# A change to a kernel

A Trainium2 kernel in raw Bass. Each change is traced through the code before it is run; then its result is given, and at the end why.

## The inputs

From the reference program:

~~~python
kernel_name = 'mk_xattn_seq_d1_seqx_r8_836d87'
~~~

The reference program's inputs, by name, type and shape:

~~~text
x: float32 [128, 64, 128]
ctx_1024: float32 [128, 64, 128]
L0_xattn_Wq: float32 [128, 1024]
L0_xattn_Wk: float32 [128, 1024]
L0_xattn_Wv: float32 [128, 1024]
L0_xattn_Wo: float32 [1024, 128]
L0_xattn_bo: float32 [128]
L0_xattn_W1: float32 [128, 512]
L0_xattn_b1: float32 [512]
L0_xattn_W2: float32 [512, 128]
L0_xattn_b2: float32 [128]
~~~

## The kernel

This version passes the check below. Parts that the changes do not touch are left out, as marked.

~~~python
from contextlib import ExitStack
import concourse.bass as bass
from concourse import mybir
FP32 = mybir.dt.float32
FP32R = mybir.dt.float32r
ALU = mybir.AluOpType
ACT = mybir.ActivationFunctionType
AX = mybir.AxisListType
def cross_attention_block(nc, x, context, wq, wk, wv, wo, bo, w1, b1, w2, b2, out):
    sequences, length, dim = x.shape
    inner = wq.shape[1]
    ff = w1.shape[1]
    d_head = 64
    P = 128
    HP = inner // P
    FC = ff // P
    tokens = sequences * length
    PAIRS = tokens // P
    GROUPS = PAIRS // 2
    GT = 2 * P
    HALF = HP // 2
    BANK = 512
    Q = 32
    SCALE = float(d_head) ** -0.5
    ROUNDS = PAIRS // 4
    FT = 4 * P
    FSTEPS = tokens // FT
# ... lines 28 to 31 left out
    with ExitStack() as outer:
        def sb(name, shape, dt=FP32, to=outer):
            return to.enter_context(nc.sbuf_tensor(name, shape, dt))
        def sem(name, to=outer):
            return to.enter_context(nc.semaphore(name))
        bank = [outer.enter_context(nc.psum_tensor(f"bank{n}", [P, BANK], FP32)) for n in range(8)]
        ident = sb("ident", [P, P])
        wq_hi, wq_lo = sb("wq_hi", [P, inner], FP32R), sb("wq_lo", [P, inner], FP32R)
        wk_hi, wk_lo = sb("wk_hi", [P, inner], FP32R), sb("wk_lo", [P, inner], FP32R)
# ... lines 41 to 45 left out
        with ExitStack() as ctx:
            blocks = [[sb(f"{of}_blocks{n}", [P, 2, 4, Q], to=ctx) for n in range(2)] for of in "xc"]
            turned = [[sb(f"{of}_turned{n}", [P, 2, P], to=ctx) for n in range(2)] for of in "xc"]
            xT_hi = [sb(f"xT_hi{n}", [P, GT], FP32R, ctx) for n in range(2)]
            xT_lo = [sb(f"xT_lo{n}", [P, GT], FP32R, ctx) for n in range(2)]
            cT_hi = [sb(f"cT_hi{n}", [P, 2, 3 * length], FP32R, ctx) for n in range(2)]
            cT_lo = [sb(f"cT_lo{n}", [P, 2, 3 * length], FP32R, ctx) for n in range(2)]
            cvo = [sb(f"cvo{n}", [P, 2, HP, dim], to=ctx) for n in range(4)]
            probs = [sb(f"probs{n}", [P, 2 * HP, length], to=ctx) for n in range(2)]
            blocksT = [sb(f"blocksT{n}", [P, 4, Q, 2, HP], to=ctx) for n in range(2)]
            probsT = [sb(f"probsT{n}", [P, 4, Q, 2, HP], to=ctx) for n in range(2)]
            wq_f, wk_f, wv_f = blocksT[0][:, 0:2], blocksT[0][:, 2:4], blocksT[1][:, 0:2]
            wo_f, wvT = blocksT[1][:, 2:4], probsT[0][:, 0:2]
            wq_f, wk_f, wv_f = (w.rearrange("p a b c d -> p (a b c d)") for w in (wq_f, wk_f, wv_f))
            wo_f, wvT = (w.rearrange("p a b c d -> p (a b c d)").rearrange("p (h n) -> p h n", h=HP)
                         for w in (wo_f, wvT))
            top = [sb(f"top{n}", [P, 2 * HP], to=ctx) for n in range(2)]
            total = [sb(f"total{n}", [P, 2 * HP], to=ctx) for n in range(2)]
            inverse = [sb(f"inverse{n}", [P, 2 * HP], to=ctx) for n in range(2)]
            score_bank, proj_bank, out_bank = bank[0:2], bank[2:6], bank[7]
            vo_bank = [bank[0], bank[1], bank[7], bank[6]]
            wq_loaded, wk_loaded = sem("wq_loaded", ctx), sem("wk_loaded", ctx)
            wv_loaded, wo_loaded = sem("wv_loaded", ctx), sem("wo_loaded", ctx)
            w12_loaded, w12_hi = sem("w12_loaded", ctx), sem("w12_hi", ctx)
            w12_ready = sem("w12_ready", ctx)
            biases_loaded = sem("biases_loaded", ctx)
            zeroed, ident_ready = sem("zeroed", ctx), sem("ident_ready", ctx)
            wv_turned, wvT_ready = sem("wv_turned", ctx), sem("wvT_ready", ctx)
            vo_ready = sem("vo_ready", ctx)
            weights_hi = sem("weights_hi", ctx)
            weights_lo = sem("weights_lo", ctx)
            arrived = [[sem(f"{of}_arrived{n}", ctx) for n in range(2)] for of in "xc"]
            x1_loaded = sem("x1_loaded", ctx)
            kT_zeroed = sem("kT_zeroed", ctx)
            inputs_turned = sem("inputs_turned", ctx)
            hi_ready = sem("hi_ready", ctx)
            lo_ready = sem("lo_ready", ctx)
# ... lines 83 to 129 left out
            def steps_without_qk(p):
                return 1 if isinstance(p, int) and p == PAIRS - 1 else 0
            def proj_made(p, n):
                if isinstance(p, int) and p < 0:
                    return 4 * p + 8 + n - 3
                return 8 * p + 8 + n + 1 - 4 * steps_without_qk(p)
            def taken(p, n):
                if isinstance(p, int) and p < 0:
                    return (proj_dve, p + 3) if n == 7 else (proj_act, 3 * p + 6 + n - 3)
                if n % 4 == 3:
                    return proj_dve, 2 * p + 2 + n // 4 + 1 - steps_without_qk(p)
                return proj_act, 6 * p + 6 + (n + 1 if n < 3 else n) - 3 * steps_without_qk(p)
            with nc.Block() as block:
                @block.sync
                def _(sp):
                    def load_blocks(of, t, n):
                        for q in range(4):
                            sp.dma_start(blocks[of][n][q * Q:(q + 1) * Q, :, :, :],
                                         block_rows[of][q][:, bass.ds(t, 2), :, :]).then_inc(arrived[of][n], 16)
                    sp.dma_start(wv_f[:, :], wv).then_inc(wv_loaded, 16)
                    sp.dma_start(wo_f[:, :, :], wo.rearrange("(h p) n -> p h n", p=P)).then_inc(wo_loaded, 16)
                    load_blocks(0, 0, 0)
                    sp.dma_start(wq_f[:, :], wq).then_inc(wq_loaded, 16)
                    load_blocks(1, 0, 0)
                    sp.dma_start(wk_f[:, :], wk).then_inc(wk_loaded, 16)
                    load_blocks(0, 2, 1)
                    load_blocks(1, 2, 1)
                    sp.dma_start(bo_all[:, :], bo.partition_broadcast(P)).then_inc(biases_loaded, 16)
                    with nc.allow_non_contiguous_dma(reason="512 biases, once"):
                        sp.dma_start(b1_col[:, :], b1.rearrange("(c p) -> p c", p=P)).then_inc(biases_loaded, 16)
                        sp.dma_start(b2_col[:, :], b2.rearrange("(p o) -> p o", o=1)).then_inc(biases_loaded, 16)
                    sp.dma_start(w1_f[:, :], w1).then_inc(w12_loaded, 16)
                    sp.dma_start(w2_f[:, :, :], w2.rearrange("(c p) n -> p c n", p=P)).then_inc(w12_loaded, 16)
                    for q in range(4):
                        ts = slice(q * PAIRS // 4, (q + 1) * PAIRS // 4)
                        sp.dma_start(x1[:, ts, :], x_rows[:, ts, :]).then_inc(x1_loaded, 16)
                    def load(i, n):
                        sp.wait_ge(inputs_turned, 4 * i + 2 * n - 2)
                        for of in range(2):
                            load_blocks(of, i * 4 + 2 * n, n)
                    def move(g, n):
                        sp.wait_ge(probs_turned, 4 * g + 4)
                        if not isinstance(g, int) or g > 1:
                            sp.wait_ge(out_ready, 2 * g - 2)
                        for a in range(4):
                            for b in range(4):
                                sp.dma_start(
                                    probsT[n][b * Q:(b + 1) * Q, a, :, :, :].rearrange("p q t h -> p (q t h)"),
                                    blocksT[n][a * Q:(a + 1) * Q, b, :, :, :].rearrange("p q t h -> p (q t h)")
                                ).then_inc(moved[n], 16)
                    load(1, 0)
                    load(1, 1)
                    move(0, 0)
                    with sp.Fori(2, ROUNDS) as i:
                        load(i, 0)
                        move(2 * i - 3, 1)
                        load(i, 1)
                        move(2 * i - 2, 0)
                    move(GROUPS - 3, 1)
                    move(GROUPS - 2, 0)
                    with sp.Fori(0, FSTEPS // 2) as i:
                        for n in range(2):
                            sp.wait_ge(y_ready, 2 * i + n + 1)
                            sp.dma_start(out_rows[:, bass.ds(i * 8 + 4 * n, 4), :],
                                         y[n][:, :, :]).then_inc(stored[n], 16)
                    for n in range(2):
                        sp.wait_ge(stored[n], 16 * (FSTEPS // 2))
                @block.gpsimd
                def _(pool):
                    def add_bias(i, n):
                        at = x1[:, bass.ds(i * 4 + 2 * n, 2), :]
                        nc.gpsimd.tensor_tensor(at, at, bo_all[:, :].unsqueeze(1).broadcast_to([P, 2, dim]),
                                                ALU.add).then_inc(bias_added, 1)
                    def split_inputs(i, n):
                        pool.wait_ge(hi_ready, 4 * i + 2 * n + 1)
                        nc.gpsimd.tensor_tensor(xT_lo[n][:, :], turned[0][n][:, :, :].rearrange("p t n -> p (t n)"),
                                                xT_hi[n][:, :].bitcast(FP32), ALU.subtract).then_inc(lo_ready, 1)
                        pool.wait_ge(hi_ready, 4 * i + 2 * n + 2)
                        nc.gpsimd.tensor_tensor(cT_lo[n][:, :, 0:P], turned[1][n][:, :, :],
                                                cT_hi[n][:, :, 0:P].bitcast(FP32), ALU.subtract)
                        nc.gpsimd.tensor_tensor(cT_lo[n][:, :, P:P + length], turned[1][n][:, :, 0:length],
                                                cT_hi[n][:, :, 0:length].bitcast(FP32),
                                                ALU.subtract).then_inc(lo_ready, 1)
                    def normalise(i, j):
                        p = 4 * i + j
                        for h in range(2):
                            s = slice(h * HP, (h + 1) * HP)
                            v = probs[j % 2][:, s, :]
                            pool.wait_ge(exp_ready, 2 * p + h + 1)
                            pool.wait_ge(inverse_ready, 2 * p + h + 1)
                            nc.gpsimd.tensor_tensor(
                                v, v, inverse[j % 2][:, s].unsqueeze(2).broadcast_to([P, HP, length]),
                                ALU.mult).then_inc(probs_ready, 1)
                    def copy_x1(t, n):
                        pool.wait_ge(x1_turned, t - 1)
                        nc.gpsimd.tensor_copy(x1_in[n][:, :, :], x1[:, bass.ds(t * 4, 4), :]).then_inc(copied, 1)
                    nc.gpsimd.memset(ident[:, :], 0.0).then_inc(zeroed, 1)
                    pool.wait_ge(zeroed, 1)
                    nc.gpsimd.affine_select(out=ident[:, :], in_=ident[:, :], compare_op=ALU.not_equal,
                                            fill=1.0, base=0, pattern=[[-1, P]],
                                            channel_multiplier=1).then_inc(ident_ready, 1)
                    for n in range(2):
                        nc.gpsimd.memset(kT[n][:, :, :, :, :], 0.0).then_inc(kT_zeroed, 1)
                    split_inputs(0, 0)
                    split_inputs(0, 1)
                    pool.wait_ge(biases_loaded, 48)
                    pool.wait_ge(x1_loaded, 64)
                    for n in range(2):
                        add_bias(0, n)
                    with pool.Fori(0, ROUNDS - 1) as i:
                        for j in range(4):
                            if j % 2:
                                split_inputs(i + 1, j // 2)
                            normalise(i, j)
                            if j % 2:
                                add_bias(i + 1, j // 2)
                    for j in range(2):
                        normalise(ROUNDS - 1, j)
                    pool.wait_ge(proj_ready, proj_made(PAIRS - 3, 7))
                    pool.wait_ge(w12_loaded, 32)
                    nc.gpsimd.tensor_copy(w1_hi[:, :], w1_f[:, :]).then_inc(w12_hi, 1)
                    nc.gpsimd.tensor_copy(w2_hi[:, :, :], w2_f[:, :, :]).then_inc(w12_hi, 1)
                    pool.wait_ge(w12_hi, 1)
                    nc.gpsimd.tensor_tensor(w1_lo[:, :], w1_f[:, :], w1_hi[:, :].bitcast(FP32),
                                            ALU.subtract).then_inc(w12_ready, 1)
                    pool.wait_ge(w12_hi, 2)
                    nc.gpsimd.tensor_tensor(w2_lo[:, :, :], w2_f[:, :, :], w2_hi[:, :, :].bitcast(FP32),
                                            ALU.subtract).then_inc(w12_ready, 1)
                    for j in range(2, 4):
                        normalise(ROUNDS - 1, j)
                    pool.wait_ge(out_added, PAIRS)
                    with pool.Fori(0, (FSTEPS - 6) // 2) as i:
                        for n in range(2):
                            copy_x1(2 * i + n + 5, 1 - n)
                @block.tensor
                def _(pe):
                    def first_qk(which):
                        pe.wait_ge(weights_lo, 5 + which)
                        pe.wait_ge(lo_ready, 1 + which)
                        for n in range(4):
                            if which:
                                pe.wait_ge(*taken(-2, 4 + n))
                            make_qk(0, which, n)
                    def make_qk(n, which, bank_no):
                        hi, lo = (wq_hi, wq_lo) if which == 0 else (wk_hi, wk_lo)
                        if which == 0:
                            in_hi, in_lo = xT_hi[n][:, :], xT_lo[n][:, :]
# ... lines 277 to 279 left out
                        for h in range(2):
# ... lines 281 to 285 left out
                            last = nc.tensor.matmul(o, lo[:, cols], in_hi, start=False, stop=True)
                        last.then_inc(proj_ready, 1)
                    def scores(i, j):
                        p, g = 4 * i + j, j // 2
                        for h in range(HP):
# ... lines 291 to 302 left out
                            if h % HALF == HALF - 1:
                                last.then_inc(scores_ready, 1)
                    def make_cvo(i, j):
                        p, g = 4 * i + j, j // 2
                        pe.wait_ge(lo_ready, 4 * i + 2 * g + 2)
                        for n in range(4):
                            odd, hs = n // 2, slice(4 * (n % 2), 4 * (n % 2) + 4)
                            pe.wait_ge(*taken(p - 1, n if steps_without_qk(p) else 4 + n))
                            rows = slice(odd * length, odd * length + P)
                            c_hi, c_lo = cT_hi[g][:, j % 2, rows], cT_lo[g][:, j % 2, rows]
# ... lines 313 to 335 left out
                    def turn_last(t, h):
                        pe.wait_ge(probs_ready, 2 * (PAIRS - 2 + t) + h + 1)
                        pe.wait_ge(*taken(PAIRS - 1, 2 * t + h))
                        for n in range(HALF):
                            at = 2 * (h * HALF + n)
                            last = nc.tensor.transpose(
                                proj_bank[2 * t + h][:, n * P:(n + 1) * P],
                                probs[t][:, at:at + 2, :].rearrange("p s k -> p (s k)"), ident[:, :])
                        last.then_inc(last_turned, 1)
                    def step(i, j, more):
                        p, g = 4 * i + j, j // 2
                        if not isinstance(p, int) or p >= 4:
                            attend(p - 4, j)
                        make_cvo(i, j)
                        scores(i, j)
                        if more or j < 2:
                            for n in range(4):
                                qk_bank(i, j, n)
                    def qk_bank(i, j, n):
                        p, g = 4 * i + j, j // 2
                        pe.wait_ge(lo_ready, 4 * i + 2 * g + 3 + j % 2)
                        pe.wait_ge(*taken(p, n))
                        make_qk((g + 1) % 2, j % 2, n)
                    def turn_x1(t, n, before):
                        if isinstance(t, int):
                            pe.wait_ge(out_added, 4 * t + 4)
                        else:
                            pe.wait_ge(copied, t - 4)
                        if before:
                            pe.wait_ge(x1_lo_ready, t)
                        for s in range(4):
                            src = x1[:, 4 * t + s, :] if isinstance(t, int) else x1_in[n][:, s, :]
                            last = nc.tensor.transpose(in_bank[:, s * P:(s + 1) * P], src, ident[:, :])
                        last.then_inc(x1_turned, 1)
                    def up(t, n, before, chunks=range(FC)):
                        if isinstance(t, int) and t == 0:
# ... lines 372 to 382 left out
                    def down(t, n, before):
# ... lines 384 to 387 left out
                        for c in range(FC):
# ... lines 389 to 392 left out
                            last = nc.tensor.matmul(down_bank[:, :], w2_hi[:, c, :], hidden_lo[n][:, c, :],
                                                    start=False, stop=c == FC - 1)
                        last.then_inc(down_ready, 1)
                    def turn_y(t, n, before):
                        pe.wait_ge(yT_ready, t + 1)
                        if before:
                            pe.wait_ge(y_ready, t)
                        else:
                            pe.wait_ge(out_added, PAIRS)
                        for s in range(4):
                            last = nc.tensor.transpose(back_bank[:, s * P:(s + 1) * P], yT[n][:, s * P:(s + 1) * P],
                                                       ident[:, :])
                        last.then_inc(y_turned, 1)
                    pe.wait_ge(ident_ready, 1)
                    pe.wait_ge(wv_loaded, 16)
                    for h in range(HP):
                        last = nc.tensor.transpose(score_bank[h // 4][:, (h % 4) * P:(h % 4 + 1) * P],
                                                   wv_f[:, h * P:(h + 1) * P], ident[:, :])
                    last.then_inc(wv_turned, 1)
                    pe.wait_ge(wvT_ready, 1)
                    pe.wait_ge(wo_loaded, 16)
                    for odd in range(2):
                        r = slice(odd * d_head, (odd + 1) * d_head)
                        for h in range(HP):
                            last = nc.tensor.matmul(vo_bank[2 * odd + h // 4][:, (h % 4) * P:(h % 4 + 1) * P],
                                                    wvT[r, h, :], wo_f[r, h, :], start=True, stop=True)
                            if h % 4 == 3:
                                last.then_inc(vo_ready, 1)
                    first_qk(0)
                    first_qk(1)
                    pe.wait_ge(kT_zeroed, 2)
                    for j in range(4):
                        step(0, j, True)
                    with pe.Fori(1, ROUNDS - 1) as i:
                        for j in range(4):
                            step(i, j, True)
                    for j in range(4):
                        if j == 3:
                            turn_x1(0, 0, False)
                        step(ROUNDS - 1, j, False)
# ... lines 433 to 477 left out
                def _(act):
                    def round_inputs(of, i, n):
                        act.wait_ge(inputs_turned, 4 * i + 2 * n + 1 + of)
                        t = turned[of][n]
                        if of == 0:
                            nc.scalar.activation(xT_hi[n][:, :], t[:, :, :].rearrange("p t n -> p (t n)"),
                                                 ACT.Copy).then_inc(hi_ready, 1)
                        else:
                            nc.scalar.activation(cT_hi[n][:, :, 0:P], t[:, :, :], ACT.Copy)
                            nc.scalar.activation(cT_hi[n][:, :, P:P + length], t[:, :, 0:length],
                                                 ACT.Copy).then_inc(hi_ready, 1)
                    def take_q(n, bank_no, made):
                        act.wait_ge(proj_ready, made)
                        nc.scalar.activation(qT[n][:, 2 * bank_no:2 * bank_no + 2, :],
                                             proj_bank[bank_no][:, :].rearrange("p (h t) -> p h t", h=2),
                                             ACT.Copy).then_inc(proj_act, 1)
                    def take_k(n, bank_no, made):
                        act.wait_ge(proj_ready, made)
                        k = kT[n][:, 2 * bank_no:2 * bank_no + 2, :, :, :].rearrange("p h t s k -> p (h t) s k")
                        src = proj_bank[bank_no][:, :].rearrange("p (m s k) -> p m s k", s=2, k=length)
                        nc.scalar.activation(k[0:d_head, :, 0:4:3, :], src[0:d_head], ACT.Copy)
                        nc.scalar.activation(k[d_head:P, :, 1:3, :], src[d_head:P],
                                             ACT.Copy).then_inc(proj_act, 1)
                    def exponentials(i, j, h):
                        p = 4 * i + j
                        v = probs[j % 2][:, h * HP:(h + 1) * HP, :]
                        act.wait_ge(shifted, 2 * p + h + 1)
                        nc.scalar.activation(v, v, ACT.Exp, scale=SCALE).then_inc(exp_ready, 1)
                    def take_cvo(i, j, n):
                        p = 4 * i + j
                        act.wait_ge(proj_ready, proj_made(p, n))
                        src = proj_bank[n][:, :].rearrange("p (h n) -> p h n", h=4)
                        odd, hs = n // 2, slice(4 * (n % 2), 4 * (n % 2) + 4)
                        nc.scalar.activation(cvo[j][0:length, odd, hs, :], src[0:length], ACT.Copy)
                        nc.scalar.activation(cvo[j][length:P, 1 - odd, hs, :], src[length:P],
                                             ACT.Copy).then_inc(proj_act, 1)
                    def take_last(t):
                        act.wait_ge(last_turned, 2 * t + 1)
                        nc.scalar.activation(probsT[1][:, :, :, t, 0:HALF].rearrange("p a q h -> p h a q"),
                                             proj_bank[2 * t][:, :].rearrange("p (h a q) -> p h a q", h=HALF, q=Q),
                                             ACT.Copy).then_inc(probsT_act, 1)
                    def step(i, j, more):
                        p, g = 4 * i + j, j // 2
                        for n in range(3):
                            take_cvo(i, j, n)
                        if more and j % 2:
                            act.wait_ge(proj_ready, proj_made(p, 3))
                            for of in range(2):
                                round_inputs(of, i + 1, g)
                        for n in ([4, 0, 5, 1, 6] if j % 2 else [4, 5, 6, 0, 1]):
                            if n < 2:
                                exponentials(i, j, n)
                            elif more or j < 2:
                                (take_k if j % 2 else take_q)((g + 1) % 2, n - 4, proj_made(p, n))
                    def round_x1(t, n):
                        act.wait_ge(x1_turned, t + 1)
                        nc.scalar.activation(x1T_hi[n][:, :], in_bank[:, :], ACT.Copy).then_inc(x1_hi_ready, 1)
                    def gelu(t, n):
                        for c in range(FC):
                            act.wait_ge(up_ready, FC * t + c + 1)
                            nc.scalar.activation(hidden[n][:, c, :], up_bank[c][:, :], ACT.Gelu,
                                                 bias=b1_col[:, c:c + 1]).then_inc(hidden_ready, 1)
                    def add_b2(t, n):
                        act.wait_ge(down_ready, t + 1)
                        nc.scalar.activation(yT[n][:, :], down_bank[:, :], ACT.Identity,
                                             bias=b2_col[:, 0:1]).then_inc(yT_ready, 1)
                    def forward(t, n, before):
                        if before:
                            act.wait_ge(hidden_lo_ready, FC * t - FC)
                        gelu(t, n)
                        round_x1(t + 1, 1 - n)
                        if before:
                            add_b2(t - 1, 1 - n)
                    def round_vo(n):
                        act.wait_ge(vo_ready, n + 1)
                        nc.scalar.activation(vo_hi[:, n // 2, 4 * (n % 2):4 * (n % 2) + 4, :],
                                             vo_bank[n][:, :].rearrange("p (h n) -> p h n", h=4),
                                             ACT.Copy).then_inc(weights_hi, 1)
                    act.wait_ge(wv_turned, 1)
                    for n in range(2):
                        last = nc.scalar.activation(wvT[:, 4 * n:4 * n + 4, :], score_bank[n][:, :].rearrange(
                            "p (h n) -> p h n", h=4), ACT.Copy)
                    last.then_inc(wvT_ready, 1)
                    round_vo(0)
                    round_vo(1)
                    round_inputs(0, 0, 0)
                    round_vo(2)
                    round_vo(3)
                    act.wait_ge(wq_loaded, 16)
                    nc.scalar.activation(wq_hi[:, :], wq_f[:, :], ACT.Copy).then_inc(weights_hi, 1)
                    take_q(0, 0, proj_made(-2, 4))
                    round_inputs(1, 0, 0)
                    take_q(0, 1, proj_made(-2, 5))
                    act.wait_ge(wk_loaded, 16)
                    nc.scalar.activation(wk_hi[:, :], wk_f[:, :], ACT.Copy).then_inc(weights_hi, 1)
                    take_q(0, 2, proj_made(-2, 6))
                    act.wait_ge(kT_zeroed, 2)
                    for n in range(3):
                        take_k(0, n, proj_made(-1, 4 + n))
                    round_inputs(0, 0, 1)
                    round_inputs(1, 0, 1)
                    for j in range(4):
                        step(0, j, True)
                    with act.Fori(1, ROUNDS - 1) as i:
                        for j in range(4):
# ... lines 583 to 598 left out
                    forward(t, 0, True)
                    act.wait_ge(hidden_lo_ready, FC * t)
                    gelu(t + 1, 1)
                    add_b2(t, 0)
                    add_b2(t + 1, 1)
                @block.vector
                def _(dve):
                    def turn_inputs(of, i, n):
                        dve.wait_ge(arrived[of][n], 64 * i + 64)
                        if not isinstance(i, int) or i > 0:
                            dve.wait_ge(lo_ready, 4 * i + 2 * n - 2)
                        nc.vector.transpose(turned[of][n][:, :, :].rearrange("p t n -> p (t n)"),
                                            blocks[of][n][:, :, :, :].rearrange("p t a n -> p (t a n)")
                                            ).then_inc(inputs_turned, 1)
                    def shift(i, j, h):
                        p = 4 * i + j
                        s = slice(h * HP, (h + 1) * HP)
                        v = score_bank[h][:, :].rearrange("p (s k) -> p s k", k=length)
                        dve.wait_ge(scores_ready, 2 * p + h + 1)
                        nc.vector.reduce_max(top[j % 2][:, s], v, AX.X).then_inc(top_ready, 1)
                        if not isinstance(p, int) or p > 1:
                            dve.wait_ge(probs_turned, 2 * p + h - 3)
                        dve.wait_ge(top_ready, 2 * p + h + 1)
                        nc.vector.tensor_tensor(probs[j % 2][:, s, :], v,
                                                top[j % 2][:, s].unsqueeze(2).broadcast_to([P, HP, length]),
                                                ALU.subtract).then_inc(shifted, 1)
                    def take_cvo(i, j):
                        p = 4 * i + j
                        dve.wait_ge(proj_ready, proj_made(p, 3))
                        src = proj_bank[3][:, :].rearrange("p (h n) -> p h n", h=4)
                        nc.vector.tensor_copy(cvo[j][0:length, 1, HALF:HP, :], src[0:length])
                        nc.vector.tensor_copy(cvo[j][length:P, 0, HALF:HP, :],
                                              src[length:P]).then_inc(proj_dve, 1)
                    def take_q(n, made):
                        dve.wait_ge(proj_ready, made)
                        nc.vector.tensor_copy(qT[n][:, HP - 2:HP, :],
                                              proj_bank[3][:, :].rearrange("p (h t) -> p h t", h=2)
                                              ).then_inc(proj_dve, 1)
                    def take_k(n, made):
                        dve.wait_ge(proj_ready, made)
                        k = kT[n][:, HP - 2:HP, :, :, :].rearrange("p h t s k -> p (h t) s k")
                        src = proj_bank[3][:, :].rearrange("p (m s k) -> p m s k", s=2, k=length)
                        nc.vector.tensor_copy(k[0:d_head, :, 0:4:3, :], src[0:d_head])
                        nc.vector.tensor_copy(k[d_head:P, :, 1:3, :], src[d_head:P]).then_inc(proj_dve, 1)
                    def turn_blocks(p, j):
                        g = j // 2
                        if not isinstance(p, int) or p >= 4:
                            dve.wait_ge(moved[g], (p - j) * 64)
                        for h in range(2):
                            hs = slice(h * HALF, (h + 1) * HALF)
                            dve.wait_ge(probs_ready, 2 * p + h + 1)
                            nc.vector.transpose(
                                blocksT[g][:, :, :, j % 2, hs].rearrange("p b q h -> p h b q"),
                                probs[j % 2][:, h * HP:(h + 1) * HP, :].rearrange(
                                    "p (h s) (c k) -> p h (s c) k", s=2, k=Q)).then_inc(probs_turned, 1)
                    def invert_sums(p, n, h):
                        s = slice(h * HP, (h + 1) * HP)
                        dve.wait_ge(exp_ready, 2 * p + h + 1)
                        nc.vector.reduce_sum(total[n][:, s], probs[n][:, s, :], AX.X).then_inc(total_ready, 1)
                        dve.wait_ge(total_ready, 2 * p + h + 1)
                        nc.vector.reciprocal(inverse[n][:, s], total[n][:, s]).then_inc(inverse_ready, 1)
                    def take_last(t):
                        dve.wait_ge(last_turned, 2 * t + 2)
                        nc.vector.tensor_copy(probsT[1][:, :, :, t, HALF:HP].rearrange("p a q h -> p h a q"),
                                              proj_bank[2 * t + 1][:, :].rearrange("p (h a q) -> p h a q", h=HALF, q=Q)
                                              ).then_inc(probsT_dve, 1)
                    def add_output(p, groups):
                        dve.wait_ge(bias_added, groups)
                        dve.wait_ge(out_ready, p + 1)
                        at = x1[:, bass.ds(p, 1), :].rearrange("p o n -> p (o n)")
                        nc.vector.tensor_tensor(at, out_bank[:, 0:dim], at, ALU.add).then_inc(out_added, 1)
                    def step(i, j, more):
                        p, g = 4 * i + j, j // 2
                        static = isinstance(p, int)
                        if more and j % 2:
                            for of in range(2):
                                turn_inputs(of, i + 1, g)
                        if not static or p > 0:
                            invert_sums(p - 1, (j + 1) % 2, 0)
                            invert_sums(p - 1, (j + 1) % 2, 1)
                        if not static or p >= 4:
                            add_output(p - 4, 2 * i + g - 1)
                        if static and p == PAIRS - 1:
                            split_x1(0, 0)
                        if not static or 0 < p < PAIRS - 1:
                            turn_blocks(p - 1, (j + 3) % 4)
                        take_cvo(i, j)
                        shift(i, j, 0)
                        shift(i, j, 1)
                        if more or j < 2:
                            (take_k if j % 2 else take_q)((g + 1) % 2, proj_made(p, 7))
                    def split_x1(t, n):
                        dve.wait_ge(x1_hi_ready, t + 1)
                        nc.vector.tensor_tensor(x1T_lo[n][:, :], in_bank[:, :], x1T_hi[n][:, :].bitcast(FP32),
                                                ALU.subtract).then_inc(x1_lo_ready, 1)
                    def split_hidden(t, n, chunks):
                        for c in chunks:
                            dve.wait_ge(hidden_ready, FC * t + c + 1)
                            nc.vector.tensor_copy(hidden_hi[n][:, c, :], hidden[n][:, c, :]).then_inc(hidden_hi_ready, 1)
                            dve.wait_ge(hidden_hi_ready, FC * t + c + 1)
                            nc.vector.tensor_tensor(hidden_lo[n][:, c, :], hidden[n][:, c, :],
                                                    hidden_hi[n][:, c, :].bitcast(FP32),
                                                    ALU.subtract).then_inc(hidden_lo_ready, 1)
                    def add_x1(t, n, writes):
                        dve.wait_ge(y_turned, t + 1)
                        if writes is not None:
                            dve.wait_ge(stored[n], writes)
                        nc.vector.tensor_tensor(y[n][:, :, :], back_bank[:, :].rearrange("p (t n) -> p t n", t=4),
                                                x1[:, bass.ds(t * 4, 4), :], ALU.add).then_inc(y_ready, 1)
                    def forward(t, n, last):
                        split_hidden(t, n, range(FC - 1))
                        if not last:
                            split_x1(t + 1, 1 - n)
                        split_hidden(t, n, range(FC - 1, FC))
                    turn_inputs(0, 0, 0)
                    for n in range(4):
                        hs = slice(4 * (n % 2), 4 * (n % 2) + 4)
                        dve.wait_ge(weights_hi, 1 + n)
                        nc.vector.tensor_tensor(
                            vo_lo[:, n // 2, hs, :], vo_bank[n][:, :].rearrange("p (h n) -> p h n", h=4),
                            vo_hi[:, n // 2, hs, :].bitcast(FP32), ALU.subtract).then_inc(weights_lo, 1)
                    dve.wait_ge(weights_hi, 5)
                    nc.vector.tensor_tensor(wq_lo[:, :], wq_f[:, :], wq_hi[:, :].bitcast(FP32),
                                            ALU.subtract).then_inc(weights_lo, 1)
                    turn_inputs(1, 0, 0)
                    dve.wait_ge(weights_hi, 6)
                    nc.vector.tensor_tensor(wk_lo[:, :], wk_f[:, :], wk_hi[:, :].bitcast(FP32),
                                            ALU.subtract).then_inc(weights_lo, 1)
                    take_q(0, proj_made(-2, 7))
                    dve.wait_ge(kT_zeroed, 2)
                    take_k(0, proj_made(-1, 7))
                    turn_inputs(0, 0, 1)
                    turn_inputs(1, 0, 1)
                    for j in range(4):
                        step(0, j, True)
                    with dve.Fori(1, ROUNDS - 1) as i:
                        for j in range(4):
                            step(i, j, True)
# ... lines 737 to 765 left out
_INS = ["x", "ctx_1024", "L0_xattn_Wq", "L0_xattn_Wk", "L0_xattn_Wv", "L0_xattn_Wo", "L0_xattn_bo",
        "L0_xattn_W1", "L0_xattn_b1", "L0_xattn_W2", "L0_xattn_b2"]
def kernel(**inputs):
# ... lines 769 to 774 left out
    for name in _INS:
        a = _np.ascontiguousarray(inputs[name])
        arrays[f"in_{name}_dram"] = a
        args.append(nc.dram_tensor(f"in_{name}_dram", a.shape, _mybir.dt.from_np(a.dtype), kind="ExternalInput").ap())
    out = nc.dram_tensor("out_dram", inputs["x"].shape, _mybir.dt.float32, kind="ExternalOutput").ap()
# ... lines 780 to 782 left out
~~~

## The check

Each version is built for the chip and then run in the instruction-level simulator with its race detector on. The run must end, and the outputs must be finite and agree with the reference within bounds. A version can fail by a data race, a semaphore race, a deadlock, NaN or inf, wrong values, a read of memory that it has not written, or a refusal by the build. The simulator fills memory that was never written with NaN and refuses most reads of bytes that still belong to an earlier tile.

## Change 1, to the kernel above

~~~diff
--- before.py
+++ after.py
@@ -55,22 +55,25 @@
             blocksT = [sb(f"blocksT{n}", [P, 4, Q, 2, HP], to=ctx) for n in range(2)]
             probsT = [sb(f"probsT{n}", [P, 4, Q, 2, HP], to=ctx) for n in range(2)]
             wq_f, wk_f, wv_f = blocksT[0][:, 0:2], blocksT[0][:, 2:4], blocksT[1][:, 0:2]
-            wo_f, wvT = blocksT[1][:, 2:4], probsT[0][:, 0:2]
+            wo_f = blocksT[1][:, 2:4]
             wq_f, wk_f, wv_f = (w.rearrange("p a b c d -> p (a b c d)") for w in (wq_f, wk_f, wv_f))
-            wo_f, wvT = (w.rearrange("p a b c d -> p (a b c d)").rearrange("p (h n) -> p h n", h=HP)
-                         for w in (wo_f, wvT))
+            wo_f = wo_f.rearrange("p a b c d -> p (a b c d)").rearrange("p (h n) -> p h n", h=HP)
+            wvT = [probsT[0][:, 2 * odd:2 * odd + 2].rearrange("p a b c d -> p (a b c d)")
+                   .rearrange("p (h n) -> p h n", h=HP) for odd in range(2)]
             top = [sb(f"top{n}", [P, 2 * HP], to=ctx) for n in range(2)]
             total = [sb(f"total{n}", [P, 2 * HP], to=ctx) for n in range(2)]
             inverse = [sb(f"inverse{n}", [P, 2 * HP], to=ctx) for n in range(2)]
             score_bank, proj_bank, out_bank = bank[0:2], bank[2:6], bank[7]
             vo_bank = [bank[0], bank[1], bank[7], bank[6]]
             wq_loaded, wk_loaded = sem("wq_loaded", ctx), sem("wk_loaded", ctx)
-            wv_loaded, wo_loaded = sem("wv_loaded", ctx), sem("wo_loaded", ctx)
+            wv_loaded, wo_loaded = [sem(f"wv_loaded{n}", ctx) for n in range(2)], sem("wo_loaded", ctx)
             w12_loaded, w12_hi = sem("w12_loaded", ctx), sem("w12_hi", ctx)
             w12_ready = sem("w12_ready", ctx)
             biases_loaded = sem("biases_loaded", ctx)
             zeroed, ident_ready = sem("zeroed", ctx), sem("ident_ready", ctx)
-            wv_turned, wvT_ready = sem("wv_turned", ctx), sem("wvT_ready", ctx)
+            wv_turned = sem("wv_turned", ctx)
+            wvT_padded = sem("wvT_padded", ctx)
+            wvT_act, wvT_dve = sem("wvT_act", ctx), sem("wvT_dve", ctx)
             vo_ready = sem("vo_ready", ctx)
             weights_hi = sem("weights_hi", ctx)
             weights_lo = sem("weights_lo", ctx)
@@ -146,7 +149,9 @@
                         for q in range(4):
                             sp.dma_start(blocks[of][n][q * Q:(q + 1) * Q, :, :, :],
                                          block_rows[of][q][:, bass.ds(t, 2), :, :]).then_inc(arrived[of][n], 16)
-                    sp.dma_start(wv_f[:, :], wv).then_inc(wv_loaded, 16)
+                    for n in range(2):
+                        half = slice(n * inner // 2, (n + 1) * inner // 2)
+                        sp.dma_start(wv_f[:, half], wv[:, half]).then_inc(wv_loaded[n], 16)
                     sp.dma_start(wo_f[:, :, :], wo.rearrange("(h p) n -> p h n", p=P)).then_inc(wo_loaded, 16)
                     load_blocks(0, 0, 0)
                     sp.dma_start(wq_f[:, :], wq).then_inc(wq_loaded, 16)
@@ -160,7 +165,7 @@
                         sp.dma_start(b2_col[:, :], b2.rearrange("(p o) -> p o", o=1)).then_inc(biases_loaded, 16)
                     sp.dma_start(w1_f[:, :], w1).then_inc(w12_loaded, 16)
                     sp.dma_start(w2_f[:, :, :], w2.rearrange("(c p) n -> p c n", p=P)).then_inc(w12_loaded, 16)
-                    for q in range(4):
+                    def load_x1(q):
                         ts = slice(q * PAIRS // 4, (q + 1) * PAIRS // 4)
                         sp.dma_start(x1[:, ts, :], x_rows[:, ts, :]).then_inc(x1_loaded, 16)
                     def load(i, n):
@@ -178,7 +183,10 @@
                                     blocksT[n][a * Q:(a + 1) * Q, b, :, :, :].rearrange("p q t h -> p (q t h)")
                                 ).then_inc(moved[n], 16)
                     load(1, 0)
+                    load_x1(0)
                     load(1, 1)
+                    for q in range(1, 4):
+                        load_x1(q)
                     move(0, 0)
                     with sp.Fori(2, ROUNDS) as i:
                         load(i, 0)
@@ -232,19 +240,26 @@
                         nc.gpsimd.memset(kT[n][:, :, :, :, :], 0.0).then_inc(kT_zeroed, 1)
                     split_inputs(0, 0)
                     split_inputs(0, 1)
-                    pool.wait_ge(biases_loaded, 48)
-                    pool.wait_ge(x1_loaded, 64)
-                    for n in range(2):
-                        add_bias(0, n)
-                    with pool.Fori(0, ROUNDS - 1) as i:
+                    for j in range(4):
+                        if j % 2:
+                            split_inputs(1, j // 2)
+                        normalise(0, j)
+                        if j == 1:
+                            pool.wait_ge(biases_loaded, 48)
+                            pool.wait_ge(x1_loaded, 64)
+                        if j % 2:
+                            add_bias(0, j // 2)
+                    add_bias(1, 0)
+                    with pool.Fori(1, ROUNDS - 1) as i:
                         for j in range(4):
                             if j % 2:
                                 split_inputs(i + 1, j // 2)
                             normalise(i, j)
                             if j % 2:
-                                add_bias(i + 1, j // 2)
+                                add_bias(i + j // 2, 1 - j // 2)
                     for j in range(2):
                         normalise(ROUNDS - 1, j)
+                    add_bias(ROUNDS - 1, 1)
                     pool.wait_ge(proj_ready, proj_made(PAIRS - 3, 7))
                     pool.wait_ge(w12_loaded, 32)
                     nc.gpsimd.tensor_copy(w1_hi[:, :], w1_f[:, :]).then_inc(w12_hi, 1)
@@ -264,7 +279,7 @@
                 @block.tensor
                 def _(pe):
                     def first_qk(which):
-                        pe.wait_ge(weights_lo, 5 + which)
+                        pe.wait_ge(weights_lo, 4 if which else 1)
                         pe.wait_ge(lo_ready, 1 + which)
                         for n in range(4):
                             if which:
@@ -404,22 +419,26 @@
                                                        ident[:, :])
                         last.then_inc(y_turned, 1)
                     pe.wait_ge(ident_ready, 1)
-                    pe.wait_ge(wv_loaded, 16)
                     for h in range(HP):
+                        if h % 4 == 0:
+                            pe.wait_ge(wv_loaded[h // 4], 16)
                         last = nc.tensor.transpose(score_bank[h // 4][:, (h % 4) * P:(h % 4 + 1) * P],
                                                    wv_f[:, h * P:(h + 1) * P], ident[:, :])
-                    last.then_inc(wv_turned, 1)
-                    pe.wait_ge(wvT_ready, 1)
+                        if h % 4 == 3:
+                            last.then_inc(wv_turned, 1)
+                    pe.wait_ge(wvT_padded, 2)
                     pe.wait_ge(wo_loaded, 16)
                     for odd in range(2):
-                        r = slice(odd * d_head, (odd + 1) * d_head)
                         for h in range(HP):
+                            if odd == 0 and h % 4 == 0:
+                                pe.wait_ge(*((wvT_act, 1) if h == 0 else (wvT_dve, 1)))
                             last = nc.tensor.matmul(vo_bank[2 * odd + h // 4][:, (h % 4) * P:(h % 4 + 1) * P],
-                                                    wvT[r, h, :], wo_f[r, h, :], start=True, stop=True)
+                                                    wvT[odd][:, h, :], wo_f[:, h, :], start=True, stop=True)
                             if h % 4 == 3:
                                 last.then_inc(vo_ready, 1)
                     first_qk(0)
                     first_qk(1)
+                    pe.wait_ge(weights_lo, 6)
                     pe.wait_ge(kT_zeroed, 2)
                     for j in range(4):
                         step(0, j, True)
@@ -554,23 +573,21 @@
                                              vo_bank[n][:, :].rearrange("p (h n) -> p h n", h=4),
                                              ACT.Copy).then_inc(weights_hi, 1)
                     act.wait_ge(wv_turned, 1)
-                    for n in range(2):
-                        last = nc.scalar.activation(wvT[:, 4 * n:4 * n + 4, :], score_bank[n][:, :].rearrange(
-                            "p (h n) -> p h n", h=4), ACT.Copy)
-                    last.then_inc(wvT_ready, 1)
+                    src = score_bank[0][:, :].rearrange("p (h n) -> p h n", h=4)
+                    nc.scalar.activation(wvT[0][0:d_head, 0:4, :], src[0:d_head], ACT.Copy)
+                    nc.scalar.activation(wvT[1][d_head:P, 0:4, :], src[d_head:P], ACT.Copy).then_inc(wvT_act, 1)
+                    round_inputs(0, 0, 0)
+                    act.wait_ge(wq_loaded, 16)
+                    nc.scalar.activation(wq_hi[:, :], wq_f[:, :], ACT.Copy).then_inc(weights_hi, 1)
                     round_vo(0)
                     round_vo(1)
-                    round_inputs(0, 0, 0)
+                    act.wait_ge(wk_loaded, 16)
+                    nc.scalar.activation(wk_hi[:, :], wk_f[:, :], ACT.Copy).then_inc(weights_hi, 1)
+                    round_inputs(1, 0, 0)
                     round_vo(2)
                     round_vo(3)
-                    act.wait_ge(wq_loaded, 16)
-                    nc.scalar.activation(wq_hi[:, :], wq_f[:, :], ACT.Copy).then_inc(weights_hi, 1)
-                    take_q(0, 0, proj_made(-2, 4))
-                    round_inputs(1, 0, 0)
-                    take_q(0, 1, proj_made(-2, 5))
-                    act.wait_ge(wk_loaded, 16)
-                    nc.scalar.activation(wk_hi[:, :], wk_f[:, :], ACT.Copy).then_inc(weights_hi, 1)
-                    take_q(0, 2, proj_made(-2, 6))
+                    for n in range(3):
+                        take_q(0, n, proj_made(-2, 4 + n))
                     act.wait_ge(kT_zeroed, 2)
                     for n in range(3):
                         take_k(0, n, proj_made(-1, 4 + n))
@@ -710,20 +727,31 @@
                         if not last:
                             split_x1(t + 1, 1 - n)
                         split_hidden(t, n, range(FC - 1, FC))
-                    turn_inputs(0, 0, 0)
-                    for n in range(4):
+                    def split_vo(n):
                         hs = slice(4 * (n % 2), 4 * (n % 2) + 4)
-                        dve.wait_ge(weights_hi, 1 + n)
                         nc.vector.tensor_tensor(
                             vo_lo[:, n // 2, hs, :], vo_bank[n][:, :].rearrange("p (h n) -> p h n", h=4),
                             vo_hi[:, n // 2, hs, :].bitcast(FP32), ALU.subtract).then_inc(weights_lo, 1)
-                    dve.wait_ge(weights_hi, 5)
+                    nc.vector.memset(wvT[0][d_head:P, :, :], 0.0).then_inc(wvT_padded, 1)
+                    nc.vector.memset(wvT[1][0:d_head, :, :], 0.0).then_inc(wvT_padded, 1)
+                    dve.wait_ge(wv_turned, 2)
+                    src = score_bank[1][:, :].rearrange("p (h n) -> p h n", h=4)
+                    nc.vector.tensor_copy(wvT[0][0:d_head, 4:8, :], src[0:d_head])
+                    nc.vector.tensor_copy(wvT[1][d_head:P, 4:8, :], src[d_head:P]).then_inc(wvT_dve, 1)
+                    turn_inputs(0, 0, 0)
+                    dve.wait_ge(weights_hi, 1)
                     nc.vector.tensor_tensor(wq_lo[:, :], wq_f[:, :], wq_hi[:, :].bitcast(FP32),
                                             ALU.subtract).then_inc(weights_lo, 1)
                     turn_inputs(1, 0, 0)
-                    dve.wait_ge(weights_hi, 6)
+                    for n in range(2):
+                        dve.wait_ge(weights_hi, 2 + n)
+                        split_vo(n)
+                    dve.wait_ge(weights_hi, 4)
                     nc.vector.tensor_tensor(wk_lo[:, :], wk_f[:, :], wk_hi[:, :].bitcast(FP32),
                                             ALU.subtract).then_inc(weights_lo, 1)
+                    for n in range(2, 4):
+                        dve.wait_ge(weights_hi, 3 + n)
+                        split_vo(n)
                     take_q(0, proj_made(-2, 7))
                     dve.wait_ge(kT_zeroed, 2)
                     take_k(0, proj_made(-1, 7))
~~~

### Trace

1. The diff, in order.
- `wvT` becomes two views of `probsT[0]`: dim-1 slices 0:2 and 2:4.
- `wv_loaded` becomes two semaphores. `wvT_ready` gives way to `wvT_padded`, `wvT_act`, `wvT_dve`.
- SP loads `wv` in two column halves. The `x1` loads move behind `load(1, 0)`, three of them behind `load(1, 1)` too.
- Pool peels round 0 and shifts each `add_bias`.
- PE: `first_qk` thresholds become 1 and 4, a wait for 6 is added, `wv_turned` counts twice, and vo matmuls take all 128 rows.
- ACT reorders its prologue. DVE gets two memsets, two copies, `split_vo` and new thresholds.

2. Shapes. With `k=length` and 512 columns split over HP slots, the indices `h // 4` over two banks give HP = 8, inner = 1024, length = 64. One `probsT[0]` row holds 4·32·2·8 = 2048 floats, and each half of 1024 is 8 heads × 128. The views `wvT[0]` and `wvT[1]` fill the tensor exactly and are disjoint, and no SBUF is added. The `wv` halves are columns 0:512 and 512:1024. Heads 0 to 3 read the first and 4 to 7 the second, matching `pe.wait_ge(wv_loaded[h // 4], 16)`.

3. Is every byte of both `wvT` written before the matmuls? For `wvT[0]`, rows 0:64 heads 0:4 come from ACT, rows 0:64 heads 4:8 from DVE, and rows 64:128 from a memset. For `wvT[1]`, rows 64:128 come from ACT and DVE and rows 0:64 from a memset. PE waits `wvT_padded` 2, then `wvT_act` 1 at h = 0 and `wvT_dve` 1 at h = 4, both in the odd = 0 pass, so odd = 1 is covered. The unsignalled first copy on each engine precedes a signalled one on the same engine; the Trainium skill (PSUM page) calls the ScalarE and VectorE queues strict FIFO, so the second's completion covers it. Writers never overlap, so nothing is needed between them.

4. Is the value still right? Product `wvT[0][:, h, :]` with `wo_f[:, h, :]` adds zeros times finite loaded weights for rows 64:128, and keeps rows 0:64. That equals the former half contraction, and odd = 1 mirrors it. Partitions start at 0 or 64 in source and destination alike.

5. PSUM in the prologue. Transposes 0 to 3 fill bank 0, `wv_turned` = 1, and ACT reads bank 0 while PE fills bank 1. DVE reads bank 1 only at 2. Could vo matmuls meet a reader? Bank 0 is rewritten after `wvT_act` and bank 1 after `wvT_dve`. The third and fourth go to banks 7 and 6, unused before. ACT reads each after `vo_ready` n+1, and DVE reads after the matching `weights_hi`. No pair meets in one bank.

6. Counts of `weights_hi` on ACT: wq 1, vo0 2, vo1 3, wk 4, vo2 5, vo3 6. DVE waits 1 for wq, `2 + n` = 2, 3 for vo0 and vo1, 4 for wk, and `3 + n` = 5, 6 for n = 2, 3. All match. `weights_lo` then reads wq 1, vo0 2, vo1 3, wk 4, vo2 5, vo3 6. `first_qk(0)` at 1 has wq, `first_qk(1)` at 4 has wk, and step 0 sits behind 6, so vo weights are complete and banks 0, 1 are drained before `scores`. `first_qk` uses banks 2 to 5, which no vo stage touches. The bodies of `make_qk`, `make_cvo` and `scores` are partly left out and unchanged.

7. Does the reordered prologue cycle? DVE does the memsets, waits `wv_turned` 2 (PE needs only loads and `ident`), copies, and turns x (`inputs_turned` 1). ACT copies, rounds x (`hi_ready` 1) and does wq (1). DVE does wq_lo and turns context (2). PE's vo matmuls need only `wo_loaded` and the copies. ACT rounds vo0 and vo1, does wk, rounds context (`hi_ready` 2), then vo2 and vo3. Pool's `split_inputs(0, 0)` needs 1 and 2. PE `first_qk(0)` needs `lo_ready` 1 and precedes ACT's `take_q`, whose thresholds are 1, 2, 3. `first_qk(1)` needs `proj_act` 1 to 3 and `proj_dve` 1; DVE's `take_q` follows split 3, which depends on ACT work ahead of `take_q`. No cycle.

8. Overlays. `probsT[0]` is next overwritten by `move(0, 0)`, behind `probs_turned` 4. Those DVE transposes follow DVE's wait for `weights_hi` 6, which follows `vo_ready` 4, hence PE's last read of `wvT` and `wo_f`. `blocksT[0]` over wq_f and wk_f is rewritten by DVE after waits 1 and 4 and after its own reads, which its `proj_ready` waits in `take_q` and `take_k` cover, since PE waited for `weights_lo` 1 and 4 first. Closed by that chain.

9. Pool bias order. Old: (0,0),(0,1), then two per round. New: (0,0) at j=1 and (0,1) at j=3 of round 0, then (1,0). Loop i=1 gives (1,1), (2,0); last trip R-2 gives (R-2,1), (R-1,0); the tail adds (R-1,1). Every group occurs once, ascending. DVE wants `2 * i + g - 1`, the count including group (i-1, g). Step(1,0) wants 1, step(1,2) wants 2, step(2,0) wants 3, step(2,2) wants 4, step(R-1,2) wants 2R-2.

10. Can those waits close a loop? (0,1) is added after `normalise(0, 3)`, which needs `inverse_ready` of pair 3, made in DVE step(1,0) ahead of its `add_output`, which wants only 1. Step(1,1) turns inputs at `lo_ready` 6, given by Pool's split (1,0); step(1,3) wants 8, given by split (1,1) before `normalise(0, 3)`. Step(2,2) wants 4, which Pool adds after `normalise(1, 1)`, fed by step(1,2). The final group is added after `normalise(R-1, 1)` and ahead of Pool's `proj_ready` wait; its readers are pairs R·4-2 and after. Each is produced earlier than required.

11. The `x1` loads. `load(1, 0)` waits `inputs_turned` 2 and `load(1, 1)` waits 4, both reached in DVE's prologue without Pool's `x1_loaded` wait. Pool waits 48 and 64 at j = 1 before the first `add_bias`; all four DMAs total 64. `move(0, 0)` follows the loads and wants pairs 0 and 1 normalised, both issued by Pool ahead of its wait. `x1` readers come through `bias_added`. Split and normalise order on Pool is as before the peel.

12. Weighing. No fault on any printed line. The riskiest new access is the full-height read `wvT[odd][:, h, :]` of bytes written by ACT and DVE; `pe.wait_ge(wvT_padded, 2)` with the `wvT_act` and `wvT_dve` waits closes it. Early `first_qk` is closed by the counts 1, 4 and 6. The forecast is a pass.

Verdict before the run: it passes the check (chance of passing: 88 in 100).

### Result

The version passed the check.

## Why change 1 passed

A near version failed with a semaphore race:

~~~text
SemaphoreRace: PE (I-499) waits for semaphore $102 wv_loaded >= 16, which can be met by SP (I-52) (incremented it to 16) and also by SP (I-53) (incremented it to 32): on hardware the wait may pass after either.
~~~

From that version to this one (the hunks that bear on the fault; 6 others are left out):

~~~diff
--- before.py
+++ after.py
@@ -67,5 +67,5 @@
             vo_bank = [bank[0], bank[1], bank[7], bank[6]]
             wq_loaded, wk_loaded = sem("wq_loaded", ctx), sem("wk_loaded", ctx)
-            wv_loaded, wo_loaded = sem("wv_loaded", ctx), sem("wo_loaded", ctx)
+            wv_loaded, wo_loaded = [sem(f"wv_loaded{n}", ctx) for n in range(2)], sem("wo_loaded", ctx)
             w12_loaded, w12_hi = sem("w12_loaded", ctx), sem("w12_hi", ctx)
             w12_ready = sem("w12_ready", ctx)
@@ -151,5 +152,5 @@
                     for n in range(2):
                         half = slice(n * inner // 2, (n + 1) * inner // 2)
-                        sp.dma_start(wv_f[:, half], wv[:, half]).then_inc(wv_loaded, 16)
+                        sp.dma_start(wv_f[:, half], wv[:, half]).then_inc(wv_loaded[n], 16)
                     sp.dma_start(wo_f[:, :, :], wo.rearrange("(h p) n -> p h n", p=P)).then_inc(wo_loaded, 16)
                     load_blocks(0, 0, 0)
@@ -411,9 +422,10 @@
                     for h in range(HP):
                         if h % 4 == 0:
-                            pe.wait_ge(wv_loaded, 16 + 16 * (h // 4))
+                            pe.wait_ge(wv_loaded[h // 4], 16)
                         last = nc.tensor.transpose(score_bank[h // 4][:, (h % 4) * P:(h % 4 + 1) * P],
                                                    wv_f[:, h * P:(h + 1) * P], ident[:, :])
                         if h % 4 == 3:
                             last.then_inc(wv_turned, 1)
+                    pe.wait_ge(wvT_padded, 2)
                     pe.wait_ge(wo_loaded, 16)
                     for odd in range(2):
~~~

The easiest place to break is the split load of `wv`. PE transposes heads 0 to 3 after the first column half and heads 4 to 7 after the second, so the first wait must mean that one particular DMA. `then_inc(wv_loaded[n], 16)` with `pe.wait_ge(wv_loaded[h // 4], 16)` gives each half its own semaphore, and each has one incrementer.

The near version put both DMAs on one `wv_loaded` and waited `16 + 16 * (h // 4)`. The message names the wait for 16 (I-499) and the two SP increments (I-52 to 16, I-53 to 32): either may satisfy it. The deciding rule comes from the message and from the Trainium skill's DMA page: a DMA's +16 is made of increments by independently finishing engines, completion is not FIFO per issuing engine, and two DMAs in flight sharing one semaphore can satisfy a wait before the earlier one has landed. PE could then transpose columns 0:512 of `wv_f` too early.

The shared `x1_loaded` and `biases_loaded` are safe because Pool waits only for their full sums, 64 (four DMAs) and 48 (three).

The near version also lacked `pe.wait_ge(wvT_padded, 2)` at this place. Its message does not speak of this, and that difference alone was not run.

On a chip. No chip run of this version is shown, and a pass in the simulator leaves that open.

The trace in hindsight. The forecast was right. Step 7 says that PE's vo matmuls need only `wo_loaded` and the copies; they also wait at `pe.wait_ge(wvT_padded, 2)`, as step 3 has it, and DVE issues those memsets first, so there is still no cycle. Steps 3 and 6 carried the new operand and the changed thresholds: `wvT_padded` reaches 2, and `weights_hi` and `weights_lo` each reach 6 in the order waited for. Step 2 paired the `wv` halves with their waits, but never asked why two semaphores were needed, and step 12 named the `wvT` read as the riskiest instead. That leaves the near version's fault closed only implicitly. Step 11 totals 64 for `x1_loaded`, which is the right reason a shared semaphore works there. The pass agrees with the cycle checks of steps 7 and 10 in the simulator. The bodies of `make_qk`, `make_cvo` and `scores`, mentioned in step 6, are partly left out and unchanged.

To carry over. When one DMA load is split so that a consumer can start on the first piece, check that each partial wait has a semaphore raised by that piece alone; a shared one is sound only for a wait on the full sum, or where each increment that the wait does not count is ordered after the wait or after the increments that it counts.
